# A change to a kernel

A Trainium2 kernel in raw Bass. Each change is traced through the code before it is run; then its result is given, and at the end why.

## The inputs

From the reference program:

~~~python
kernel_name = 'mk_recurrent_d1_jaxref_r8_88a42d'
~~~

The reference program's inputs, by name, type and shape:

~~~text
L0_attn_hidden_states: float32 [8, 512, 256]
L0_attn_Wq: float32 [256, 32, 64]
L0_attn_bq: float32 [32, 64]
L0_attn_Wk: float32 [256, 8, 64]
L0_attn_bk: float32 [8, 64]
L0_attn_Wv: float32 [256, 8, 64]
L0_attn_bv: float32 [8, 64]
L0_attn_Wo: float32 [32, 64, 256]
L0_attn_bo: float32 [256]
L0_attn_sinks: float32 [32]
L0_ffn_weight: float32 [256, 256]
L0_ffn_weight_scale: float32 []
L0_ffn_bias: float32 [256]
~~~

## The kernel

This version passes the check below. Parts that the changes do not touch are left out, as marked.

~~~python
from contextlib import ExitStack
import numpy as np
import concourse.bass as bass
import concourse.mybir as mybir
F32 = mybir.dt.float32
F32R = mybir.dt.float32r
BF16 = mybir.dt.bfloat16
U32 = mybir.dt.uint32
ALU = mybir.AluOpType
ACT = mybir.ActivationFunctionType
AX = mybir.AxisListType
P = 128
BATCH, SEQ, M = 8, 512, 256
HEADS, KV, D = 32, 8, 64
GROUP = HEADS // KV
TILES = SEQ // P
KT = M // P
HALF = D // 2
QUAD = P // HALF
QUADS = KV // QUAD
STEPS = BATCH * KV
NR = 2 * GROUP
DV = D + 1
V_SLOTS = KV + 1
W_K, W_V, W_Q = 0, QUADS * 2 * P, QUADS * 2 * P + KV * D
# ... lines 26 to 28 left out
SCALE = D ** -0.25
# ... lines 30 to 41 left out
FIRST_CHUNKS = KT
Q_IN = 16 * 2
K_IN = 16 * 6
BLOCKS = [[k for k in (t - 1, t + 1, t) if 0 <= k < TILES] for t in range(TILES)]
FIRST = [sum(len(b) for b in BLOCKS[:t]) for t in range(TILES + 1)]
CUT = [sum(len(b) - 1 for b in BLOCKS[:t]) for t in range(TILES + 1)]
NB, NCUT = FIRST[-1], CUT[-1]
def upto(eng, sem, count):
    if count > 0:
        eng.wait_ge(sem, count)
def stand_apart(eng, passed):
    eng.sem_inc(passed, 1)
def back(step, q, n):
    return (step, q - n) if q >= n else (step - 1, q - n + TILES)
def real(step):
    return 0 <= step < STEPS
def window(q):
# ... lines 59 to 77 stand in the diff
                           out):
    x_t = x.rearrange("b (t p) m -> b p t m", p=P)
    out_t = out.rearrange("b (t p) m -> b p t m", p=P)
    with ExitStack() as ctx:
        def sb(name, shape, dt):
            return ctx.enter_context(nc.sbuf_tensor(name, shape, dt))
        w_hi = sb("w_hi", [P, KT, W_ALL], F32R)
        w_lo = sb("w_lo", [P, KT, W_ALL], F32R)
        wo_hi = sb("wo_hi", [P, KV * KT * M], F32R)
        wo_lo = sb("wo_lo", [P, KV * KT * M], F32R)
        ffn_hi = sb("ffn_hi", [P, KT * M], F32R)
        ffn_lo = sb("ffn_lo", [P, KT * M], F32R)
        q_bias = sb("q_bias", [P, 2 * KV], F32)
        k_bias = sb("k_bias", [P, 2 * QUADS], F32)
        v_bias = sb("v_bias", [P, KV * D], F32)
        ffn_bias = sb("ffn_bias", [P, M], F32)
        out_bias = sb("out_bias", [P, M], F32)
# ... lines 95 to 117 left out
        absmax = sb("absmax", [P, BATCH], F32)
# ... lines 119 to 131 left out
        qT_full = sb("qT_full", [P, 2, GROUP, SEQ], F32R)
        qT_high = sb("qT_high", [P, 2, GROUP, SEQ], F32R)
        kT_high = sb("kT_high", [P, 3, SEQ], F32R)
        kT_low = sb("kT_low", [P, 3, SEQ], F32R)
        v = sb("v", [P, V_SLOTS, TILES, DV], F32)
        neg_parts = sb("neg_parts", [P, 2, 2, NR], F32R)
        turned_rows = sb("turned_rows", [NR, 2 * P], F32)
        junk = sb("junk", [P, 2, 3 * P], BF16)
        row_max = sb("row_max", [P, 2, 2, GROUP], F32)
        neg_max = sb("neg_max", [P, 2, GROUP], F32)
        sink_arg = sb("sink_arg", [P, 2, 2, GROUP], F32)
        sink_exp = sb("sink_exp", [P, 2, TILES, GROUP], F32)
        stage = sb("stage", [P, 2 * CHUNK], F32)
        prob = stage[:, 0:NP * GROUP * P].rearrange("p (s n) -> p s n", s=NP)
        den = sb("den", [P, GROUP], F32)
        rden = sb("rden", [P, GROUP], F32)
        o_norm = sb("o_norm", [P, GROUP, D], F32)
# ... lines 149 to 153 left out
        score = [bank(f"score{i}") for i in range(2)]
        pv_bank = bank("pv_bank")
        acc = [bank(f"acc{i}") for i in range(2)]
        pv = pv_bank[:, 0:GROUP * DV].rearrange("p (h d) -> p h d", h=GROUP)
# ... lines 158 to 162 left out
        s_rows_in = sem("rows_in")
        s_ones_ready = sem("ones_ready")
# ... lines 165 to 204 left out
        s_odd_done = sem("odd_done")
        s_rope = sem("rope")
# ... lines 207 to 222 left out
        s_max_rows_done = sem("max_rows_done")
        s_max_pe = sem("max_pe")
        s_max_done = sem("max_done")
        s_small_self = sem("small_self")
        s_mh_done = sem("mh_done")
# ... lines 228 to 263 left out
        def _(sp):
            def load_x(m):
                if m >= 3:
                    sp.wait_ge(s_ln_done, m - 1)
                buf, got, _ = first_x(m)
                sp.dma_start(buf[:, :, :], x_t[m]).then_inc(got, 16)
            def load_chunk(n):
                if n >= 2:
                    sp.wait_ge(s_w_lo_done, n - 1)
                sp.dma_start(staged(n), chunks[n][0]).then_inc(stage_in[n % 2], 16)
            def keys_in(t):
                quad, r = t // QUAD, slice(t % QUAD, P, QUAD)
                sp.wait_ge(s_k_lo, 2 * quad + 2)
                upto(sp, s_score_pe, NB * (t - 2))
                upto(sp, s_kT_in, K_IN * t)
                for row, part in ((0, k_first_hi), (HALF, k_second_hi), (D, k_first_hi), (D + HALF, k_second_hi)):
                    sp.dma_start(kT_high[row:row + HALF, t % 3, :].bitcast(F32), part[r, :]).then_inc(s_kT_in, 16)
                for row, part in ((0, k_first), (HALF, k_second)):
                    sp.dma_start(kT_low[row:row + HALF, t % 3, :].bitcast(F32), part[r, :]).then_inc(s_kT_in, 16)
            def queries_in(a):
                parts = ((0, q_first, q_first_hi, s_first_lo, s_qT_first_in),
                         (HALF, q_second, q_second_hi, s_second_lo, s_qT_second_in))
                upto(sp, s_score_pe, NB * (a - 1))
                for row, low, high, ready, done in parts:
                    sp.wait_ge(ready, a + 1)
                    upto(sp, done, Q_IN * a)
                    sp.dma_start(qT_full[row:row + HALF, a % 2, :, :].bitcast(F32), low[:, :]).then_inc(done, 16)
                    sp.dma_start(qT_full[D + row:D + row + HALF, a % 2, :, :].bitcast(F32), high[:, :]) \
                        .then_inc(done, 16)
            def highs_in(b):
                sp.wait_ge(s_qT_first_in, Q_IN * (b + 1))
                sp.wait_ge(s_qT_second_in, Q_IN * (b + 1))
# ... lines 296 to 308 stand in the diff
            def step(it):
                n, k = it // KV, it % KV
# ... lines 311 to 328 stand in the diff
                    sp.wait_ge(s_xq_done, 2)
                    sp.dma_start(x_in[:, :, :], x_t[1]).then_inc(s_x_got, 16)
                if k == 2 and 0 <= n < BATCH:
                    if n == 0:
                        sp.wait_ge(s_ln_done, BATCH)
                    else:
                        sp.wait_ge(s_out_put, 32 * n)
                    sp.dma_start(x_res[:, :, :], x_t[n]).then_inc(s_res_got, 16)
                if k == KV - 1 and 0 <= n < BATCH - 2:
                    sp.wait_ge(s_xq_done, 2 * n + 4)
                    sp.dma_start(x_in[:, :, :], x_t[n + 2]).then_inc(s_x_got, 16)
            load_x(0)
            load_chunk(0)
            load_chunk(1)
            for dst, src in consts:
                sp.dma_start(dst, src).then_inc(s_const_in, 16)
            load_x(1)
# ... lines 346 to 348 left out
            for m in range(3, BATCH):
# ... lines 350 to 356 left out
            sp.wait_ge(s_out_put, 32 * BATCH)
        @block.gpsimd
        def _(pool):
# ... lines 360 to 364 left out
            nc.gpsimd.memset(ones[:, :], 1.0).then_inc(s_ones_ready, 1)
# ... lines 366 to 377 left out
            def turn_even(a):
                pool.wait_ge(s_even_done, a + 1)
                upto(pool, s_qT_first_in, Q_IN * a)
                upto(pool, s_qT_second_in, Q_IN * a)
                nc.gpsimd.tensor_tensor(q_first[:, :], q_even[:, :], cos[:, :], ALU.mult).then_inc(s_rope, 1)
                nc.gpsimd.tensor_tensor(q_second[:, :], q_even[:, :], sin[:, :], ALU.mult).then_inc(s_rope, 1)
            def turn_odd(a):
                pool.wait_ge(s_odd_done, a + 1)
# ... lines 386 to 401 left out
            def keys_sum(quad):
                pool.wait_ge(s_k_turned, 4 * quad + 4)
# ... lines 404 to 407 left out
            def keys_low(quad):
                pool.wait_ge(s_k_hi, 2 * quad + 2)
                nc.gpsimd.tensor_tensor(k_first[:, :], k_first[:, :], k_first_hi[:, :], ALU.subtract) \
                    .then_inc(s_k_lo, 1)
                nc.gpsimd.tensor_tensor(k_second[:, :], k_second[:, :], k_second_hi[:, :], ALU.subtract) \
                    .then_inc(s_k_lo, 1)
# ... lines 414 to 418 left out
            def cut(c, q):
                for n, k in enumerate(BLOCKS[q]):
                    if k == q:
                        continue
                    pool.wait_ge(s_exp_done, NB * c + FIRST[q] + n + 1)
                    sign = 1 if k > q else -1
                    pr = prob[:, q % 2 * 3 + n, :].rearrange("p (h n) -> p h n", h=GROUP)
                    stand_apart(pool, s_pool_passed)
                    nc.gpsimd.affine_select(out=pr, in_=pr, compare_op=ALU.is_ge, fill=0.0, base=0,
                                            pattern=[[0, GROUP], [sign, P]], channel_multiplier=-sign) \
                        .then_inc(s_cut_done, 1)
            def step(it):
                n, k = it // KV, it % KV
                a = it + 2
                quad = 2 * n + 1 + k // 4
                new_keys = k in (2, 6) and quad < BATCH * QUADS
                for q in range(TILES):
                    if it < 0 and (it + 2) * TILES + q + 2 < BATCH:
                        rstd_of((it + 2) * TILES + q + 2)
                    if (k, q) == (1, 2) and 0 <= n < BATCH - 1:
# ... lines 439 to 444 stand in the diff
                        turn_even(a)
                    if q == 1 and real(a):
# ... lines 447 to 455 stand in the diff
            rstd_of(0)
            rstd_of(1)
            for it in range(-2, STEPS + 1):
                step(it)
        @block.scalar
        def _(act):
            def chunk_high(n):
                act.wait_ge(stage_in[n % 2], 16 * (n // 2 + 1))
                if n == FFN_CHUNK:
                    act.wait_ge(s_const_in, 16 * len(consts))
                    nc.scalar.activation(staged(n), staged(n), ACT.Copy, scale=scale_w[:, 0:1]).then_inc(s_w_scaled, 1)
                    act.wait_ge(s_w_scaled, 1)
                nc.scalar.activation(chunks[n][1], staged(n), ACT.Copy).then_inc(s_w_hi_done, 1)
            act.wait_ge(s_id_ready, 3)
            nc.scalar.activation(ident_b[:, :], ident[:, :], ACT.Copy).then_inc(s_id_ready, 1)
            nc.scalar.activation(ident_r[:, :], ident[:, :], ACT.Copy).then_inc(s_id_ready, 1)
# ... lines 472 to 477 left out
            def scale_x(m):
                act.wait_ge(s_inv_ready, 1)
                act.wait_ge(s_xn_done, m + BATCH if m else 1)
# ... lines 481 to 487 left out
            def exps(c, q, n):
                act.wait_ge(s_score_pe, NB * c + FIRST[q] + n + 1)
                nc.scalar.activation(prob[:, q % 2 * 3 + n, :], score[(FIRST[q] + n) % 2][:, :], ACT.Exp) \
                    .then_inc(s_exp_done, 1)
            def even_out(a):
                act.wait_ge(s_q_pe, 2 * a + 1)
                upto(act, s_rope, 6 * (a - 1) + 2)
                nc.scalar.activation(q_even[:, :], ring[1][:, :], ACT.Identity,
                                     bias=q_bias[:, a % KV * 2:a % KV * 2 + 1]).then_inc(s_even_done, 1)
            def odd_out(a):
                act.wait_ge(s_q_pe, 2 * a + 2)
                upto(act, s_rope, 6 * a)
                nc.scalar.activation(q_odd[:, :], ring[1][:, :], ACT.Identity,
                                     bias=q_bias[:, a % KV * 2 + 1:a % KV * 2 + 2]).then_inc(s_odd_done, 1)
            def first_high(a):
                act.wait_ge(s_rope, 6 * a + 4)
                nc.scalar.activation(q_first_hi[:, :].bitcast(F32R), q_first[:, :], ACT.Copy).then_inc(s_first_hi, 1)
            def second_high(a):
                act.wait_ge(s_rope, 6 * a + 6)
                nc.scalar.activation(q_second_hi[:, :].bitcast(F32R), q_second[:, :], ACT.Copy) \
                    .then_inc(s_second_hi, 1)
            def keys_high(quad):
                act.wait_ge(s_k_summed, 2 * quad + 2)
                nc.scalar.activation(k_first_hi[:, :].bitcast(F32R), k_first[:, :], ACT.Copy).then_inc(s_k_hi, 1)
# ... lines 512 to 522 stand in the diff
            def step(it):
                n, k = it // KV, it % KV
                a, b = it + 2, it + 1
                quad = 2 * n + 1 + k // 4
                for q in range(TILES):
                    fill = (it + 2) * TILES + q
                    other = chunk_at(n, k, q)
                    if it == 0 and q == 0:
                        scale_x(0)
                        act.wait_ge(s_w_lo_done, N_CHUNKS)
                    if q == 0 and real(a):
                        even_out(a)
                    if real(it):
                        exps(it, q, 0)
                        exps(it, q, 1)
                    if q == 0 and real(a):
                        odd_out(a)
                    if other is not None and other[0] == "x":
                        x_high(other[1], 0)
                        x_high(other[1], 1)
                    if other is not None and other[0] == "xq":
                        xq_turned(n, 0)
# ... lines 545 to 560 stand in the diff
                    if (k, q) in ((2, 0), (4, 0)) and 0 <= n < BATCH:
                        ffn_exp(n, k // 2 - 1)
                    if (k, q) == (6, 0) and 1 <= n + 1 < BATCH:
                        scale_x(n + 1)
            chunk_high(0)
            chunk_high(1)
            for k in range(KT):
                x_high(0, k)
            for it in range(-2, STEPS + 1):
                step(it)
        @block.vector
        def _(dve):
            def statistics(buf, tiles):
                for t in tiles:
                    nc.vector.bn_stats(stats[:, t, :], buf[:, t, :]).then_inc(s_ln_bn, 1)
            def moments_of(i):
                upto(dve, s_xn_done, i)
# ... lines 578 to 608 left out
            def quantise(m, j):
# ... lines 610 to 613 left out
                upto(dve, s_xqT_pe, KT * m)
# ... lines 615 to 619 left out
            def ffn_bias_on(n, j):
                upto(dve, s_fin_done, (n - 1) * 2 + j + 1)
# ... lines 622 to 626 left out
            def ffn_clamp(n, j):
                dve.wait_ge(s_ffn_z, n * 2 + 2)
                dve.wait_ge(s_xq_done, n * 2 + 2)
                upto(dve, s_gate_done, n * 2 + j)
# ... lines 631 to 640 left out
            def ffn_gate(n, j):
                dve.wait_ge(s_ffn_inverse, n * 8 + j * 4 + 4)
                pair = gate[:, 2 * j:2 * j + 2, :]
                nc.vector.tensor_tensor(pair, pair, ffn_e[:, :, :], ALU.mult).then_inc(s_gate_done, 1)
            def gated(n, j):
# ... lines 646 to 648 left out
                pair = gate[:, 2 * j:2 * j + 2, :]
# ... lines 650 to 654 left out
                nc.vector.tensor_tensor(pair, sums, pair, ALU.mult).then_inc(s_gated, 1)
            def keys_turn(quad, odd):
                dve.wait_ge(s_k_pe, 2 * quad + odd + 1)
                b = k_bias[:, quad % QUADS * 2 + odd:quad % QUADS * 2 + odd + 1]
                if odd:
                    parts = ((k_first_hi, sin), (k_second_hi, cos))
                else:
                    upto(dve, s_kT_in, K_IN * QUAD * quad)
                    parts = ((k_first, cos), (k_second, sin))
                for dst, turn in parts:
                    nc.vector.scalar_tensor_tensor(dst[:, :], ring[1][:, :], b, turn[:, :], ALU.add, ALU.mult) \
                        .then_inc(s_k_turned, 1)
            def values(m, t):
                dve.wait_ge(s_v_pe, TILES * m + t + 1)
                last = KV - 1 + m % 2
                nc.vector.tensor_tensor(v[:, 0:KV - 1, t, 0:D],
                                        ring[1][:, 0:(KV - 1) * D].rearrange("p (g d) -> p g d", d=D),
                                        v_bias[:, 0:(KV - 1) * D].rearrange("p (g d) -> p g d", d=D), ALU.add)
                nc.vector.tensor_tensor(v[:, last, t, 0:D], ring[1][:, (KV - 1) * D:], v_bias[:, (KV - 1) * D:],
                                        ALU.add).then_inc(s_v_done, 1)
            def maximum(b, q, h):
                dve.wait_ge(s_max_pe, TILES * GROUP * b + GROUP * q + heads_of(q).index(h) + 1)
                if q % 2 == 0 and h == 0:
                    upto(dve, s_neg_done, 2 * b + q // 2 - 2 + 1)
                k0, cols = window(q)
                m0 = (k0 - q + 1) * P
                stand_apart(dve, s_dve_passed)
                nc.vector.tensor_tensor_reduce(junk[:, h % 2, 0:cols], ring[h % 2][:, 0:cols], mask[:, m0:m0 + cols],
                                               1.0, LOWEST, ALU.add, ALU.max,
                                               row_max[:, q // 2, q % 2, h:h + 1]).then_inc(s_max_done, 1)
            def negated(s, pair):
                g, i = s % KV, 2 * s + pair
                dve.wait_ge(s_max_done, TILES * GROUP * s + 2 * GROUP * (pair + 1))
                upto(dve, s_sink_done, i - 1)
                n_s = neg_sink[:, g * GROUP:(g + 1) * GROUP].rearrange("p (a h) -> p a h", a=1) \
                    .broadcast_to([P, 2, GROUP])
# ... lines 691 to 701 stand in the diff
                dve.wait_ge(s_sink_done, 2 * c + q // 2 + 1)
                dve.wait_ge(s_pv_pe, i + 1)
                nc.vector.tensor_tensor(den[:, :], pv[:, :, D], sink_exp[:, c % 2, q, :], ALU.add) \
                    .then_inc(s_norm_self, 1)
                dve.wait_ge(s_norm_self, 2 * i + 1)
                nc.vector.reciprocal(rden[:, :], den[:, :]).then_inc(s_norm_self, 1)
                dve.wait_ge(s_norm_self, 2 * i + 2)
                upto(dve, s_oT_pe, i)
                nc.vector.tensor_tensor(o_norm[:, :, :], pv[:, :, 0:D],
                                        rden[:, :].rearrange("p (h a) -> p h a", a=1).broadcast_to([P, GROUP, D]),
                                        ALU.mult).then_inc(s_norm_done, 1)
            def o_low(c, q):
                dve.wait_ge(s_oT_hi_done, TILES * c + q + 1)
                nc.vector.tensor_tensor(oT_lo[:, q % 2, :], ring[2][:, 0:KT * P], oT_hi[:, q % 2, :].bitcast(F32),
                                        ALU.subtract).then_inc(s_oT_lo_done, 1)
            def largest():
                dve.wait_ge(s_ln_done, BATCH)
# ... lines 719 to 728 left out
            def beside(it, n, k, q):
                m = n + 1
                fill = (it + 2) * TILES + q
                if it < 0:
                    if fill + 2 < BATCH:
                        buf, got, count = first_x(fill + 2)
                        dve.wait_ge(got, count)
                        statistics(buf, range(TILES))
                        moments_of(fill + 2)
                    if 3 <= fill + 2 <= BATCH:
                        measure(fill + 1)
                    if fill == BATCH - 1:
                        largest()
                    return
                if (k, q) in ((0, 0), (0, 1)) and n == 0:
                    exponents(0, q)
                    quantise(0, q)
                if (k, q) in ((0, 1), (0, 3)) and n >= 1:
                    gated(n - 1, q // 2)
                if (k, q) in ((1, 0), (1, 1)) and m < BATCH:
                    if q == 0:
                        dve.wait_ge(s_x_got, 16 * (m + 1))
                    statistics(x_in, (2 * q, 2 * q + 1))
                    if q == 1:
# ... lines 753 to 759 stand in the diff
                    if slot == 0:
                        ffn_clamp(n, j)
                    elif slot == 2:
                        ffn_one_more(n, j)
                    elif 3 <= slot <= 6:
                        ffn_invert(n, j, slot - 3)
                    elif slot == 7:
                        ffn_gate(n, j)
                if k >= 6 and m < BATCH:
                    if (k, q) in ((6, 2), (7, 0)):
                        exponents(m, k - 6)
                    elif (k, q) in ((6, 3), (7, 1)):
                        quantise(m, k - 6)
            def step(it):
                n, k = it // KV, it % KV
                b = it + 1
# ... lines 776 to 787 stand in the diff
                        elif other[0] == "v":
                            values(other[1], other[2])
                        elif other[0] == "x":
# ... lines 791 to 801 stand in the diff
                        normalise(fill + 2, first_x(fill + 2)[0], range(TILES))
# ... lines 803 to 809 stand in the diff
            normalise(0, x_in, range(TILES))
            measure(0)
            chunk_low(0)
            x_low(0, 0)
            x_low(0, 1)
            chunk_low(1)
            dve.wait_ge(s_const_in, 16 * len(consts))
            nc.vector.tensor_scalar(neg_sink[:, :], neg_sink[:, :], -1.0, None, ALU.mult).then_inc(s_sink_negated, 1)
            dve.wait_ge(s_x_odd_got, 16)
            statistics(gate, range(TILES))
            moments_of(1)
            keys_turn(0, 0)
            keys_turn(0, 1)
            normalise(1, gate, range(TILES))
            measure(1)
            dve.wait_ge(s_sink_negated, 1)
# ... lines 826 to 828 left out
        def _(pe):
# ... lines 830 to 847 left out
                                                    stop=(k == KT - 1 and part is ffn_lo))
                last.then_inc(s_ffn_pe, 1)
            def project(col, done):
                products = [(w, xs, k) for k in range(KT)
                            for w, xs in ((w_hi, xT_hi), (w_lo, xT_hi), (w_hi, xT_lo))]
                for n, (w, xs, k) in enumerate(products):
                    last = nc.tensor.matmul(ring[1][:, :], w[:, k, col:col + P], xs[:, k, :], start=(n == 0),
                                            stop=(n == len(products) - 1))
                last.then_inc(done, 1)
            def project_values(t):
                products = [(xs, w, k) for k in range(KT)
                            for xs, w in ((xT_hi, w_hi), (xT_hi, w_lo), (xT_lo, w_hi))]
                for n, (xs, w, k) in enumerate(products):
                    last = nc.tensor.matmul(ring[1][:, :], xs[:, k, t * P:(t + 1) * P], w[:, k, W_V:W_V + KV * D],
                                            start=(n == 0), stop=(n == len(products) - 1))
                last.then_inc(s_v_pe, 1)
            def queries(a, odd):
# ... lines 865 to 871 stand in the diff
                        pe.wait_ge(s_odd_done, 1)
                    if a == 2:
                        pe.wait_ge(s_w_lo_done, N_CHUNKS)
                project(W_Q + (a % KV * 2 + odd) * P, s_q_pe)
            def turn_max(s, pair):
                pe.wait_ge(s_neg_done, 2 * s + pair + 1)
                upto(pe, s_max_rows_done, 2 * s + pair)
                for t in range(2):
# ... lines 880 to 899 stand in the diff
                nc.tensor.matmul(ring[h % 2][:, 0:cols], qT_full[:, b % 2, h, q * P:(q + 1) * P],
                                 kT_high[:, b % 3, k0 * P:k0 * P + cols], start=True, stop=True).then_inc(s_max_pe, 1)
            def ring1_read(other):
                kind, i, j = other
                if kind == "k":
                    pe.wait_ge(s_k_turned, 4 * i + 2 * j + 2)
                elif kind == "v":
                    pe.wait_ge(s_v_done, TILES * i + j + 1)
                elif kind == "x":
                    pe.wait_ge(s_xT_lo_done, KT * i + KT)
                else:
                    pe.wait_ge(s_xqT_done, KT * i + KT)
            def scores(c, q, n):
                k, blk = BLOCKS[q][n], FIRST[q] + n
# ... lines 914 to 925 stand in the diff
                    if c % KV == 0:
                        pe.wait_ge(s_v_done, TILES * (c // KV) + min(q + 2, TILES))
                    pe.wait_ge(s_exp_done, NB * c + FIRST[q + 1])
                    pe.wait_ge(s_cut_done, NCUT * c + CUT[q + 1])
                    upto(pe, s_norm_done, TILES * c + q)
                slot = c % KV if c % KV < KV - 1 else KV - 1 + c // KV % 2
                for n, k in enumerate(BLOCKS[q]):
                    last = nc.tensor.matmul(pv[:, h, :], prob[:, q % 2 * 3 + n, h * P:(h + 1) * P],
                                            v[:, slot, k, :], start=(n == 0), stop=(n == len(BLOCKS[q]) - 1))
                if h == GROUP - 1:
                    last.then_inc(s_pv_pe, 1)
            def turn_o(c, q):
                pe.wait_ge(s_norm_done, TILES * c + q + 1)
                upto(pe, s_oT_lo_done, TILES * c + q)
                o_flat = o_norm[:, :, :].rearrange("p h d -> p (h d)")
                for k in range(KT):
# ... lines 942 to 944 left out
            def out_project(c, q):
                fresh = c % KV == 0 and q % 2 == 0
                if fresh:
                    upto(pe, s_fin_read, (c // KV - 1) * 2 + q // 2 + 1)
# ... lines 949 to 951 left out
                        col = (c % KV * KT + k) * M
                        last = nc.tensor.matmul(acc[q // 2][:, (q % 2) * M:(q % 2 + 1) * M],
                                                left[:, q % 2, k * P:(k + 1) * P], right[:, col:col + M],
                                                start=fresh and k == 0 and left is oT_hi and right is wo_hi, stop=True,
                                                skip_group_check=True)
                last.then_inc(s_wo_pe, 1)
            def largest():
                pe.wait_ge(s_amax_done, 1)
                pe.wait_ge(s_max_rows_done, 1)
                nc.tensor.transpose(ring[2][0:1, 0:P], amax[:, :], ident[:, :]).then_inc(s_amax_pe, 1)
                pe.wait_ge(s_amax_self, 3)
                nc.tensor.matmul(ring[2][:, 0:1], ones[:, :], scale_row[:, 2:3], start=True, stop=True) \
                    .then_inc(s_scale_pe, 1)
            def other_chunk(other, b, q):
                kind, i, j = other
                upto(pe, s_max_done, TILES * GROUP * b + GROUP * q)
# ... lines 968 to 973 stand in the diff
                elif kind == "x":
                    turn_x(i, 1)
                else:
                    turn_xq(i, 1)
            def step(it):
                n, k = it // KV, it % KV
                b = it + 1
# ... lines 981 to 1015 stand in the diff
                        queries(it + 2, 0)
                    if real(it):
                        scores(it, q, 0)
                        scores(it, q, 1)
                    if q == 0 and real(it + 2):
                        queries(it + 2, 1)
                    def extra():
                        if other is not None:
                            if other[0] == "x":
                                pe.wait_ge(s_xn_done, other[1] + BATCH)
                                ring2_free()
                                turn_x(other[1], 0)
                            if other[0] == "xq":
# ... lines 1029 to 1041 stand in the diff
                        weighed(2)
                        row(2)
                    else:
                        row(0)
                        extra()
                        weighed(0)
                        if real(it) and len(BLOCKS[q]) > 2:
                            scores(it, q, 2)
                        maxima_turn()
                        if it == -1 and q == 3:
                            largest()
                        row(2)
                        weighed(1)
                        row(1)
                        weighed(2)
                    heads_turn()
                    weighed(3)
                    row(3)
# ... lines 1060 to 1066 stand in the diff
            pe.wait_ge(s_xT_lo_done, KT)
            pe.wait_ge(s_w_lo_done, FIRST_CHUNKS)
            project(W_K, s_k_pe)
            pe.wait_ge(s_k_turned, 2)
            project(W_K + P, s_k_pe)
            for it in range(-2, STEPS + 1):
                step(it)
def kernel(L0_attn_hidden_states, L0_attn_Wq, L0_attn_bq, L0_attn_Wk, L0_attn_bk, L0_attn_Wv, L0_attn_bv, L0_attn_Wo,
           L0_attn_bo, L0_attn_sinks, L0_ffn_weight, L0_ffn_weight_scale, L0_ffn_bias):
    import concourse.bacc as bacc
    from concourse.bass_utils import run_bass_kernel_spmd
    def host(a):
        return np.asarray(a)
    wq = host(L0_attn_Wq).reshape(KT, P, KV, GROUP, HALF, 2).transpose(0, 1, 2, 5, 4, 3).reshape(KT, P, KV * 2 * P)
    wk = host(L0_attn_Wk).reshape(KT, P, QUADS, QUAD, HALF, 2).transpose(0, 1, 2, 5, 4, 3) \
        .reshape(KT, P, QUADS * 2 * P)
    wv = host(L0_attn_Wv).reshape(KT, P, KV * D)
    w_all = np.concatenate([wk, wv, wq], axis=2)
    b_q = host(L0_attn_bq).reshape(KV, GROUP, HALF, 2).transpose(2, 1, 0, 3).reshape(P, KV * 2)
    b_k = host(L0_attn_bk).reshape(QUADS, QUAD, HALF, 2).transpose(2, 1, 0, 3).reshape(P, QUADS * 2)
    w_o = host(L0_attn_Wo).reshape(KV * KT, P, M).transpose(1, 0, 2).reshape(P, KV * KT * M)
    w_ffn = host(L0_ffn_weight).T.reshape(KT, P, M).transpose(1, 0, 2).reshape(P, KT * M)
    inv_freq = np.float32(1.0) / np.float32(WAVELENGTH) ** (np.arange(D // 2, dtype=np.float32) * np.float32(2.0) / D)
    freqs = np.arange(SEQ, dtype=np.float32)[:, None] * inv_freq.astype(np.float32)[None, :]
    cos = np.repeat((np.cos(freqs) * np.float32(SCALE)).T, QUAD, axis=0)
    sin = np.repeat((np.sin(freqs) * np.float32(SCALE)).T, QUAD, axis=0)
    arrays = {"x": host(L0_attn_hidden_states), "w_all": w_all, "b_q": b_q, "b_k": b_k,
              "b_v": host(L0_attn_bv).reshape(KV * D), "w_o": w_o, "b_o": host(L0_attn_bo),
# ... lines 1095 to 1100 left out
    out = nc.dram_tensor("out", (BATCH, SEQ, M), F32, kind="ExternalOutput").ap()
# ... lines 1102 to 1104 left out
~~~

## The check

Each version is built for the chip and then run in the instruction-level simulator with its race detector on. The run must end, and the outputs must be finite and agree with the reference within bounds. A version can fail by a data race, a semaphore race, a deadlock, NaN or inf, wrong values, a read of memory that it has not written, or a refusal by the build. The simulator fills memory that was never written with NaN and refuses most reads of bytes that still belong to an earlier tile.

## Change 1, to the kernel above

~~~diff
--- before.py
+++ after.py
@@ -59,19 +59,19 @@
     k0 = max(q - 1, 0)
     return k0, (min(q + 1, TILES - 1) - k0 + 1) * P
 def heads_of(q):
-    return (0, 1, 2, 3) if q == 0 else (0, 2, 1, 3)
+    return (0, 1, 2, 3) if q == TILES - 1 else (0, 2, 1, 3)
 def chunk_at(n, k, q):
     if (k, q) in ((1, 2), (1, 3)):
         return ("k", 2 * n + 1, q - 2) if 0 <= n < BATCH else None
-    if (k, q) in ((5, 2), (5, 3)):
-        return ("k", 2 * n + 2, q - 2) if n + 1 < BATCH else None
+    if (k, q) in ((5, 3), (6, 1)):
+        return ("k", 2 * n + 2, k - 5) if 0 <= n and n + 1 < BATCH else None
     if k == KV - 1 and q >= 1:
         return ("v", n + 1, q - 1) if n + 1 < BATCH else None
     if (k, q) == (0, 1):
         return ("v", n, TILES - 1) if 0 <= n < BATCH else None
-    if (k, q) == (0, 3):
+    if (k, q) == (0, 2):
         return ("xq", n, 1) if 0 <= n < BATCH else None
-    if (k, q) == (5, 1):
+    if (k, q) == (5, 2):
         return ("x", n + 1, 1) if n + 1 < BATCH else None
     return None
 def gated_window_attention(nc, x, w_all, b_q, b_k, b_v, w_o, b_o, sinks, w_ffn, w_scale, b_ffn, rope_cos, rope_sin,
@@ -296,13 +296,6 @@
                 upto(sp, s_qT_high_in, 16 * b)
                 sp.dma_start(qT_high[0:D, b % 2, :, :].bitcast(F32), qT_full[D:2 * D, b % 2, :, :].bitcast(F32)) \
                     .then_inc(s_qT_high_in, 16)
-            def rows_in(s, pair):
-                sp.wait_ge(s_max_rows_done, 2 * s + pair + 1)
-                if s == 0 and pair == 0:
-                    sp.wait_ge(s_ones_ready, 3)
-                for h in range(GROUP):
-                    sp.dma_start(qT_high[D + 2 * h:D + 2 * h + 2, s % 2, h, pair * 2 * P:(pair + 1) * 2 * P]
-                                 .bitcast(F32), turned_rows[2 * h:2 * h + 2, :]).then_inc(s_rows_in, 16)
             def result(n, j):
                 sp.wait_ge(s_fin_done, n * 2 + j + 1)
                 sp.dma_start(out_t[n][:, 2 * j:2 * j + 2, :], x_res[:, 2 * j:2 * j + 2, :]).then_inc(s_out_put, 16)
@@ -311,18 +304,12 @@
                 t, a, b = it + 2, it + 2, it + 1
                 if real(b):
                     highs_in(b)
-                if real(it):
-                    rows_in(it, 1)
-                if real(t) and t % QUAD:
+                if real(t):
                     keys_in(t)
                 if k == 0 and n >= 1:
                     result(n - 1, 0)
-                if real(it + 1):
-                    rows_in(it + 1, 0)
                 if real(a):
                     queries_in(a)
-                if real(t) and t % QUAD == 0:
-                    keys_in(t)
                 if k == 0 and n >= 1:
                     result(n - 1, 1)
                 if it == 0:
@@ -439,6 +426,8 @@
                         rstd_of(n + BATCH)
                     if q == 1 and real(a):
                         turn_odd(a)
+                    if q == 3 and k == 6 and new_keys:
+                        keys_low(quad)
                     if real(it):
                         cut(it, q)
                     if q == 0 and real(a):
@@ -447,9 +436,9 @@
                         turn_rest(a)
                         first_low(a)
                         second_low(a)
-                    if q == 2 and new_keys:
+                    if (k, q) in ((2, 0), (6, 2)) and new_keys:
                         keys_sum(quad)
-                    if q == 3 and new_keys:
+                    if (k, q) == (2, 2) and new_keys:
                         keys_low(quad)
                     if k == 0 and n >= 1 and q in (1, 3):
                         finish(n - 1, q // 2)
@@ -512,11 +501,14 @@
                 nc.scalar.activation(k_second_hi[:, :].bitcast(F32R), k_second[:, :], ACT.Copy).then_inc(s_k_hi, 1)
             def max_rows(s, pair):
                 act.wait_ge(s_max_turned_pe, 2 * s + pair + 1)
-                upto(act, s_rows_in, 16 * GROUP * (2 * s + pair))
+                upto(act, s_rows_in, 16 * (2 * s + pair))
                 nc.scalar.activation(turned_rows[:, :].bitcast(F32R), ring[2][0:NR, 0:2 * P], ACT.Copy) \
                     .then_inc(s_max_rows_done, 1)
                 nc.scalar.activation(sink_exp[:, s % 2, 2 * pair:2 * pair + 2, :], sink_arg[:, pair, :, :], ACT.Exp) \
                     .then_inc(s_sink_done, 1)
+                act.wait_ge(s_max_rows_done, 2 * s + pair + 1)
+                nc.scalar.dma_start(qT_high[D:D + 2, s % 2, :, pair * 2 * P:(pair + 1) * 2 * P].bitcast(F32),
+                                    turned_rows[:, :]).then_inc(s_rows_in, 16)
             def o_high(c, q):
                 act.wait_ge(s_oT_pe, TILES * c + q + 1)
                 nc.scalar.activation(oT_hi[:, q % 2, :], ring[2][:, 0:KT * P], ACT.Copy).then_inc(s_oT_hi_done, 1)
@@ -545,16 +537,16 @@
                         xq_turned(n, 1)
                     if real(it) and len(BLOCKS[q]) > 2:
                         exps(it, q, 2)
-                    if q == 0 and real(it):
+                    if q == 1 and real(it):
                         max_rows(it, 1)
-                    if q == 2 and real(b):
+                    if q == 3 and real(b):
                         max_rows(b, 0)
                     if real(back(it, q, 2)[0]):
                         o_high(*back(it, q, 2))
                     if q == 1 and real(a):
                         first_high(a)
                         second_high(a)
-                    if q == 3 and k in (2, 6) and quad < BATCH * QUADS:
+                    if (k, q) in ((2, 1), (6, 2)) and quad < BATCH * QUADS:
                         keys_high(quad)
                     if it < 0 and fill + FIRST_CHUNKS < N_CHUNKS:
                         chunk_high(fill + FIRST_CHUNKS)
@@ -691,11 +683,11 @@
                 nc.vector.scalar_tensor_tensor(neg_max[:, :, :], row_max[:, pair, :, :], -1.0, n_s, ALU.mult, ALU.min) \
                     .then_inc(s_small_self, 1)
                 dve.wait_ge(s_small_self, i + 1)
-                parts = neg_parts[:, pair, :, :].rearrange("p t (h w) -> p t h w", w=2)
-                nc.vector.tensor_copy(parts[:, :, :, 0], neg_max[:, :, :]).then_inc(s_mh_done, 1)
+                parts = neg_parts[:, pair, :, :].rearrange("p t (w h) -> p t w h", w=2)
+                nc.vector.tensor_copy(parts[:, :, 0, :], neg_max[:, :, :]).then_inc(s_mh_done, 1)
                 nc.vector.tensor_tensor(sink_arg[:, pair, :, :], neg_max[:, :, :], n_s, ALU.subtract)
                 dve.wait_ge(s_mh_done, i + 1)
-                nc.vector.tensor_tensor(parts[:, :, :, 1], neg_max[:, :, :], parts[:, :, :, 0].bitcast(F32),
+                nc.vector.tensor_tensor(parts[:, :, 1, :], neg_max[:, :, :], parts[:, :, 0, :].bitcast(F32),
                                         ALU.subtract).then_inc(s_neg_done, 1)
             def normalised(c, q):
                 i = TILES * c + q
@@ -753,7 +745,7 @@
                         moments_of(n + BATCH)
                 if (k, q) in ((2, 1), (4, 1)) and m < BATCH:
                     normalise(n + BATCH, x_in, (k - 2, k - 1))
-                if (k, q) in ((1, 1), (1, 3)) and n < BATCH:
+                if (k, q) in ((1, 0), (1, 2)) and n < BATCH:
                     ffn_bias_on(n, q // 2)
                 if 2 <= k <= 5 and n < BATCH:
                     j, slot = k // 2 - 1, k % 2 * TILES + q
@@ -776,12 +768,13 @@
                 for q in range(TILES):
                     fill = (it + 2) * TILES + q
                     other = chunk_at(n, k, q)
-                    if q == 0 and real(it):
+                    r, tile = back(it + 1, q, 1)
+                    if q == 1 and real(it):
                         negated(it, 1)
-                    if q == 2 and real(b):
+                    if q == 3 and real(b):
                         negated(b, 0)
-                    if real(b):
-                        maximum(b, q, 0)
+                    if real(r):
+                        maximum(r, tile, 0)
                     if other is not None:
                         if other[0] == "k":
                             keys_turn(other[1], other[2])
@@ -791,11 +784,11 @@
                             x_low(other[1], 0)
                             x_low(other[1], 1)
                     beside(it, n, k, q)
-                    for h in heads_of(q)[1:]:
+                    for h in heads_of(tile)[1:]:
                         if h == GROUP - 1 and real(back(it, q, 2)[0]):
                             o_low(*back(it, q, 2))
-                        if real(b):
-                            maximum(b, q, h)
+                        if real(r):
+                            maximum(r, tile, h)
                     if real(back(it, q, 1)[0]):
                         normalised(*back(it, q, 1))
                     if it < 0 and fill + 2 < BATCH:
@@ -803,7 +796,6 @@
                     if it < 0 and fill + FIRST_CHUNKS < N_CHUNKS:
                         chunk_low(fill + FIRST_CHUNKS)
             nc.vector.memset(kT_low[D:D + 32, :, :].bitcast(F32), 1.0).then_inc(s_ones_ready, 1)
-            nc.vector.memset(qT_high[D:D + HALF, :, :, :].bitcast(F32), 0.0).then_inc(s_ones_ready, 1)
             dve.wait_ge(s_x_got, 16)
             statistics(x_in, range(TILES))
             moments_of(0)
@@ -865,7 +857,7 @@
                 if odd:
                     pe.wait_ge(s_even_done, a + 1)
                 else:
-                    upto(pe, s_max_done, TILES * GROUP * (a - 1) if a > 1 else 0)
+                    upto(pe, s_max_done, TILES * GROUP * (a - 1) - GROUP)
                     if a == KV * 0:
                         pe.wait_ge(s_k_turned, 4)
                     if a == 1:
@@ -880,20 +872,20 @@
                     last = nc.tensor.matmul(ring[2][0:NR, t * P:(t + 1) * P], neg_parts[:, pair, t, :], ident_r[:, :],
                                             start=True, stop=True)
                 last.then_inc(s_max_turned_pe, 1)
-            def score_rows(b, q, h, it):
+            def score_rows(b, q, h, it, slot):
                 if q == 0 and h == 0:
                     pe.wait_ge(s_qT_first_in, Q_IN * (b + 1))
                     pe.wait_ge(s_qT_second_in, Q_IN * (b + 1))
                     pe.wait_ge(s_kT_in, K_IN * (b + 1))
                 if h == 1:
-                    other = chunk_at(it // KV, it % KV, q)
-                    if q == 0 and real(it + 2):
+                    other = chunk_at(it // KV, it % KV, slot)
+                    if slot == 0 and real(it + 2):
                         pe.wait_ge(s_odd_done, it + 3)
                     elif other is not None:
                         ring1_read(other)
                 done = TILES * GROUP * b + GROUP * q
                 if h < 2:
-                    upto(pe, s_max_done, done - (0 if h == 1 else 1 if q == 1 else 2))
+                    upto(pe, s_max_done, done - (0 if h == 1 else 1 if q == 0 else 2))
                 else:
                     pe.wait_ge(s_max_done, done + heads_of(q).index(h - 2) + 1)
                 k0, cols = window(q)
@@ -914,12 +906,12 @@
                 if n == 0 and q == 0:
                     pe.wait_ge(s_qT_high_in, 16 * (c + 1))
                 if n == 0 and q % 2 == 0:
-                    pe.wait_ge(s_rows_in, 16 * GROUP * (2 * c + q // 2 + 1))
+                    pe.wait_ge(s_rows_in, 16 * (2 * c + q // 2 + 1))
                 upto(pe, s_exp_done, NB * c + blk - 1)
                 nc.tensor.matmul(score[blk % 2][:, :], kT_high[:, c % 3, k * P:(k + 1) * P],
                                  qT_full[:, c % 2, :, q * P:(q + 1) * P], start=True, stop=False)
-                nc.tensor.matmul(score[blk % 2][:, :], kT_low[0:D + NR, c % 3, k * P:(k + 1) * P],
-                                 qT_high[0:D + NR, c % 2, :, q * P:(q + 1) * P], start=False, stop=True) \
+                nc.tensor.matmul(score[blk % 2][:, :], kT_low[0:D + 2, c % 3, k * P:(k + 1) * P],
+                                 qT_high[0:D + 2, c % 2, :, q * P:(q + 1) * P], start=False, stop=True) \
                     .then_inc(s_score_pe, 1)
             def weigh(c, q, h):
                 if h == 0:
@@ -968,6 +960,8 @@
                 if kind == "k":
                     project(W_K + (i % QUADS * 2 + j) * P, s_k_pe)
                 elif kind == "v":
+                    if i == 0 and j == 0:
+                        pe.wait_ge(s_odd_done, 2)
                     if i == 0 and j > 0:
                         pe.wait_ge(s_v_done, j)
                     project_values(j)
@@ -981,35 +975,38 @@
                 for q in range(TILES):
                     other = chunk_at(n, k, q)
                     c1, c2, c3 = back(it, q, 1), back(it, q, 2), back(it, q, 3)
+                    r, tile = back(it + 1, q, 1)
                     def ring2_free():
                         if real(c3[0]):
                             pe.wait_ge(s_oT_lo_done, TILES * c3[0] + c3[1] + 1)
+                        elif it == 0 and q == 2:
+                            pe.wait_ge(s_max_rows_done, 2)
                     def row(h):
-                        if real(b):
-                            score_rows(b, q, h, it)
+                        if real(r):
+                            score_rows(r, tile, h, it, q)
                     def weighed(h):
                         if real(c1[0]):
                             weigh(*c1, h)
                     def maxima_turn():
-                        if q == 0 and real(it):
+                        if q == 1 and real(it):
                             ring2_free()
                             if it == 0:
                                 pe.wait_ge(s_inv_ready, 1)
                             turn_max(it, 1)
-                        if q == 2 and real(b):
+                        if q == 3 and real(b):
                             ring2_free()
                             turn_max(b, 0)
                     def heads_turn():
                         if real(c2[0]):
-                            if q == 0 and real(it):
+                            if q == 1 and real(it):
                                 pe.wait_ge(s_max_rows_done, 2 * it + 2)
-                            if q == 2 and real(b):
+                            if q == 3 and real(b):
                                 pe.wait_ge(s_max_rows_done, 2 * b + 1)
                             if other is not None and other[0] == "x":
                                 pe.wait_ge(s_xT_lo_done, KT * other[1] + 1)
                             if other is not None and other[0] == "xq":
                                 pe.wait_ge(s_xqT_done, KT * n + 1)
-                            if (k, q) in ((1, 1), (1, 3)) and n < BATCH:
+                            if (k, q) in ((1, 0), (1, 2)) and n < BATCH:
                                 pe.wait_ge(s_ffn_z, 2 * n + q // 2 + 1)
                             turn_o(*c2)
                     if q == 0 and real(it + 2):
@@ -1029,13 +1026,13 @@
                                 pe.wait_ge(s_xq_done, 2 * n + 2)
                                 ring2_free()
                                 turn_xq(n, 0)
-                            other_chunk(other, b, q)
-                        if (k, q) in ((1, 1), (1, 3)) and 0 <= n < BATCH:
+                            other_chunk(other, r, tile)
+                        if (k, q) in ((1, 0), (1, 2)) and 0 <= n < BATCH:
                             ring2_free()
                             ffn(n, q // 2)
                     if q == 0:
                         weighed(0)
-                        maxima_turn()
+                        extra()
                         row(0)
                         weighed(1)
                         row(1)
@@ -1060,7 +1057,7 @@
                     if real(c3[0]):
                         out_project(*c3)
             pe.wait_ge(s_id_ready, 5)
-            pe.wait_ge(s_ones_ready, 3)
+            pe.wait_ge(s_ones_ready, 2)
             pe.wait_ge(s_xn_done, 1)
             turn_x(0, 0)
             turn_x(0, 1)
~~~

### Trace

1. The diff in order.
- `heads_of`: the in-order head list moves from tile 0 to tile 3.
- `chunk_at`: "k" for quad 2n+2 moves to (5,3),(6,1), "xq" to (0,2), "x" to (5,2).
- SP: `rows_in` goes; `keys_in` always precedes `queries_in`.
- Pool: `keys_sum` at (2,0),(6,2); `keys_low` at (2,2),(6,3).
- ACT: `max_rows` issues one DMA to `qT_high[D:D+2]` and moves to slots 1 and 3; `keys_high` moves to (2,1),(6,2).
- DVE: `neg_parts` columns become (w h); `negated` and `maximum` move one slot later; `ffn_bias_on` at (1,0),(1,2); the `qT_high` memset goes.
- PE: changed counts for ring banks 0 to 2, K = D+2, `s_odd_done` 2, `ring2_free`, `extra()` in slot 0, `s_ones_ready` 2.

2. Do the max rows keep their meaning? NR = 8. Columns 0..3 now hold the high parts of heads 0..3 and 4..7 the low parts. After the transpose `turned_rows` is [8,256]. The destination `qT_high[D:D+2, s%2, :, 256 cols]` is [2,4,256], so row-major order sends source row 4w+h to (w,h). Both hold 2048 elements and partitions step in dim 0 only. Unequal shapes also occur in `queries_in`, [32,4,512] from [128,512]. Both sides are F32. Every head column now has its own high and low values against ones in `kT_low[64:66]`, the same sum as before. The zeros were needed only for other heads' rows, and the matmul stops at row 66. Rows 64 and 65 are fully written for each pair. Nothing reads rows 66 upward in the printed score matmuls.

3. Is the new DMA ordered? ACT waits `s_max_rows_done` 2s+pair+1 before issuing, so the source has completed. Before rewriting `turned_rows` it waits `s_rows_in` 16*(2s+pair): 0, 16, 32, up to 16*127. One DMA is in flight at a time, which meets the Trainium skill's DMA page on shared semaphores. PE waits 16*(2c+q//2+1), and the following DMA cannot start before that value. Overwriting buffer s%2 follows `s_max_turned_pe`; those matmuls follow scores(s-2) on PE, and the tensor-engine page gives in-order completion. SP's `highs_in` touches rows 0..63 only.

4. Slot map. `back(it+1,q,1)` gives slot 0 → (it,3), slots 1..3 → (it+1,0..2). `negated(it,1)` in slot 1 needs `s_max_done` 16it+16, complete after slot 0. `negated(b,0)` in slot 3 needs 16b+8, complete after slot 2. `turn_max` matches in slots 1 and 3. Scores(it,2) wait for rows from ACT's slot 1, scores(it,0) for those of slot 3 one step earlier. On ACT the exps of a slot precede `max_rows`, and PE issues their scores before `maxima_turn`, so no cycle forms. `normalised(it,2)` in slot 3 has its sink exp from slot 1.

5. Do ring 0 and ring 1 counts fit? PE in slot 0 issues rows 0,1,2,3, matching `heads_of(3)`; other slots issue 0,2,1,3. Before tile 0, ring 0's last user is head 2 at index 2 of tile 3, so done-1. Before tiles 1..3 it is index 1, so done-2. The code has exactly this. Head 1 waits for all of the previous tile. `queries(a,0)` waits 16(a-1)-4: for a = 2, 12, tiles 0..2 of step 0; for a = 1 it is -4 and skipped, and no maxima exist. At it = -1 slot 0 has no rows, so could `project_values(0)` overwrite ring 1 before `odd_out(1)` reads it? The added `s_odd_done` 2 closes this.

6. Ring 2. In slot 1 `ring2_free` waits for `o_low(it-1,2)`, then `turn_max`; `turn_o(it-1,3)` waits `s_max_rows_done` 2it+2. In slot 3 the corresponding wait is 2b+1. At it = 0 slot 1, `turn_o` is not real, so its wait is skipped; before the slot 2 transpose of xq the new branch waits `s_max_rows_done` 2. `largest` at it = -1, slot 3 waits for 1, and slot 1 of it = 0 waits `s_inv_ready` before reuse. FFN at (1,0) waits for `o_low(it-1,1)`, made in DVE's previous slot 3; its result is read in `beside` before `turn_o` passes `s_ffn_z` 2n+1. At (1,2) the same holds with 2n+2. xq is transposed at (0,2), and `row(1)` there waits for `s_xqT_done` 2n+2, ahead of both FFNs.

7. The x and key chunks. Queries in step k = 5 have a = 8n+7, batch n; k = 6 starts batch n+1. x is replaced at (5,2), between them. Row 1 there waits for `xT_lo`, so (5,3) reads complete data. For quad 2n+2, `keys_turn` even waits `s_kT_in` for t ≤ 8n+7; SP issues that key load in step k = 5, needing only scores through the previous step. Odd turn at (6,1), sum and high at (6,2), low at (6,3). At it = -2, k = 6 and quad = 0: the guard `0 <= n` omits (6,1) projection, while sum, high and low still run once on DVE's opening `keys_turn(0,*)`. Quad 2n+1 uses (1,2),(1,3), then (2,0),(2,1),(2,2).

8. Can SP block? In step k = 6 `keys_in(8n+8)` holds `queries_in(8n+8)` until Pool's (6,3). `queries_in(a)` already waits for `s_score_pe` NB*(a-1), scores of slot 3. Pool first needs that load in `turn_even(a+1)` of the next step, and PE needs it in the next step's slot 1. `keys_low` at (6,3) stands before `cut`, on nothing later. At it = -2 both loads remain within the same SP step, so the hidden opening order sees the same set of waits.

9. Key buffer `t%3` is reused after scores(it-1). Slot 0's late tile 3 reads buffer it%3, replaced only by keys it+3, which wait for scores(it). `qT_full[a%2]` is replaced after scores(it,3), later on PE than tile 3's rows.

10. `s_ones_ready`: printed increments are Pool's `ones` and DVE's `kT_low`, total 2, and PE waits 2. The left-out lines around the `ones` memset and in `ffn` cannot be checked; the printed ones balance. `neg_parts[pair]` is rewritten after `s_sink_done` i-1, which implies the earlier transpose completed. `sink_exp[b%2]` is overwritten after `s_neg_done`, behind `normalised(it-1,3)` on DVE.

11. No fault is left among the printed lines. The riskiest access is the single ACT DMA into `qT_high[64:66]`; it is closed by `s_max_rows_done` before issue and `s_rows_in` 16*(2c+q//2+1) before the scores. The ring 2 reuse at it = 0, slot 2 comes next and is closed by its own branch. The forecast is that the check should be met.

Verdict before the run: it passes the check (chance of passing: 88 in 100).

### Result

The version passed the check. It also gave the right result on a Trainium2 chip.

## Why change 1 passed

A near version failed with a data race:

~~~text
PsumBankConflict: PSUM bank conflict (core 0): PE WRITE(ring1) and the earlier Activation READ(ring1) both use PSUM bank 1, partitions 0-31, and nothing orders them: the earlier instruction is Activation instruction #19 and engine PE is only synchronized with Activation instructions through #18.
Prior Instruction I-3988 : ACT Activation wait:S[rope]>=6 out=[dt.float32@q_odd_set:[[512, 128], [1, 512]]] in=[dt.float32@ring1_set:[[512, 128], [1, 512]], dt.float32@q_bias_set+3:[[16, 128], [1, 1]], 1, 0] func=ActivationFunctionType.Identity  update:S[odd_done]++1
[cut]
~~~

From that version to this one:

~~~diff
--- before.py
+++ after.py
@@ -961,4 +961,6 @@
                     project(W_K + (i % QUADS * 2 + j) * P, s_k_pe)
                 elif kind == "v":
+                    if i == 0 and j == 0:
+                        pe.wait_ge(s_odd_done, 2)
                     if i == 0 and j > 0:
                         pe.wait_ge(s_v_done, j)
~~~

The easiest place to break was `ring[1]` at `it = -1`. `odd_out(1)` reads it on ACT, and in slot 1 `chunk_at(-1, 7, 1)` gives `("v", 0, 0)`, so `project_values(0)` writes the same bank.

Before the change, slot 0 of that step issued `row(1)` for tile 0 of step 0, which waited `s_odd_done` for `it + 3` = 2. Now `r, tile = back(it + 1, q, 1)` gives (-1, 3) in slot 0, which is not real, so that row and its wait are gone. In slot 1 only `row(0)`, on ring 0, comes before `extra()`. The wait in `other_chunk` on `s_max_done` is for 0 and is skipped. What keeps the order is `if i == 0 and j == 0:` with `pe.wait_ge(s_odd_done, 2)`.

The near version lacks just those two lines. Its message names an ACT Activation waiting `S[rope]>=6`, reading `ring1` and updating `S[odd_done]`. With `upto(act, s_rope, 6 * a)` that is a = 1. The PE write is not named by id; it is likely `project_values(0)`.

The rule is in the message, and the Trainium skill's PSUM page agrees: TensorE and ScalarE on one bank and quadrant need an order between them. On the chip an overlap raises `PSUM_COLLISION`. The near version on a chip: not run.

The trace in hindsight. Step 5 decided it: it asked whether `project_values(0)` could overwrite ring 1 before `odd_out(1)` reads it, and named the added wait for 2.

Recounted: 16(a-1)-4 is 12 at a = 2, the last `s_rows_in` wait on ACT is 16*127, and quad is 0 at `it = -2`, k = 6.

Step 8 leaned on the left-out opening of SP, and step 10 on left-out lines around the `ones` memset. The pass settles both for the simulator. Step 11 ranked the ACT DMA as riskiest; the near run shows a failure only at the ring 1 wait of step 5.

To carry over. When a change shifts work to a later slot of a software pipeline, list the waits inside the moved work and check, in the first trips where that work is absent, that the next writer of each PSUM bank still waits for its last reader.
